# A change to a kernel

A Trainium2 kernel in raw Bass. Each change is traced through the code before it is run; then its result is given, and at the end why.

## The inputs

From the reference program:

~~~python
kernel_name = 'mk_gnn_resnorm_d2_gnn_r16_2f83c0'
~~~

The reference program's inputs, by name, type and shape:

~~~text
x: float32 [2500, 128]
src: int32 [82500]
dst: int32 [82500]
edge_attr_100: float32 [82500, 100]
edge_weight: float32 [82500]
L0_gnn_mlp_w1: float32 [6, 100, 128]
L0_gnn_mlp_b1: float32 [6, 128]
L0_gnn_mlp_w2: float32 [6, 128, 128]
L0_gnn_mlp_b2: float32 [6, 128]
L0_gnn_conv_w1: float32 [6, 128, 128]
L0_gnn_conv_w2: float32 [6, 128, 128]
L0_gnn_conv_b2: float32 [6, 128]
L0_gnn_lin_w: float32 [6, 128, 128]
L0_gnn_lin_b: float32 [6, 128]
L1_gnn_W1: float32 [3, 128, 128]
L1_gnn_b1: float32 [3, 128]
L1_gnn_W2: float32 [3, 128, 128]
L1_gnn_b2: float32 [3, 128]
L1_gnn_eps: float32 [3]
~~~

## The kernel

This version passes the check below. Parts that the changes do not touch are left out, as marked.

~~~python
import concourse.bass as bass
from concourse import mybir
from contextlib import ExitStack
import math
P = 128
N = 2500
E = 82500
F = 128
G = 100
L0 = 6
L1 = 3
TPG = 4
GE = TPG * P
S = 6
U = 18
Q = U // S
NG = -(-E // GE)
NIT = NG // U
assert NG % U == 0 and U % S == 0
EP = NG * GE
WIN = 32
KMAX = N // WIN + 1
CH = 512
NCH = -(-N // CH)
NP = NCH * CH
START_MAX = N
NCOL = N + WIN
NB = NP // P
BG = NG // (L0 * NIT)
BT = BG * TPG
assert BG * L0 * NIT == NG and BG == Q
COUNT_MAX = 255
CUTOFF = 10.0
# ... lines 34 to 44 stand in the diff
    table_d = nc.dram_tensor("node_table", [NP, F], f32, kind="Internal").ap()
    with ExitStack() as ctx:
        def sb(name, shape, dt=f32):
# ... lines 48 to 50 left out
        def sem(name):
            return ctx.enter_context(nc.semaphore(name))
        def slot_sems(name, n=S):
            return [sem(f"{name}{i}") for i in range(n)]
        hT = sb("hT", [P, NP])
        aggT = sb("aggT", [P, NP])
        ident = sb("ident", [P, P])
        mean_mat = sb("mean_mat", [P, P])
        ones3 = sb("ones3", [3, P], bf16)
        iota = sb("iota", [P, NP], i16)
        half = sb("half", [P, 1])
        half_pi = sb("half_pi", [P, 1])
        eps_col = sb("eps_col", [P, 1])
        edge_w = sb("edge_w", [P, EW_N])
        b1_ln2 = sb("b1_ln2", [P, 1])
        b2_row = sb("b2_row", [1, F])
        b2_rest = sb("b2_rest", [1, 2, F])
        b2_flat = sb("b2_flat", [1, 3, F], bf16)
        b2_parts = sb("b2_parts", [3, GE], bf16)
        node_w = sb("node_w", [P, NW_N])
        cb2_ln2 = sb("cb2_ln2", [P, 1])
        gin_w = sb("gin_w", [P, GW_N])
        eps1 = sb("eps1", [P, 1])
        rel = sb("rel", [P, NG * TPG])
        cut = sb("cut", [P, NG * TPG])
        base_f = sb("base_f", [P, NG])
        base_i = sb("base_i", [P, NG], i32)
        span_max = sb("span_max", [P, 1])
        span_i = sb("span_i", [P, 1], i32)
        span_s = sb("span_s", [P, 1], i32)
        passes = sb("passes", [P, 1], i32)
        counts = sb("counts", [P, NB + 1, NCOL], bf16)
        src_f = sb("src_f", [P, NG * TPG])
        scratch = counts[:, :, :].rearrange("p b n -> p (b n)").bitcast(f32)
        dst_i, src_i, len_raw, len_mask = (scratch[:, i * NG * TPG:(i + 1) * NG * TPG] for i in range(4))
        dst_i, src_i = dst_i.bitcast(i32), src_i.bitcast(i32)
        ends, ends_all, span = (scratch[:, (4 * TPG + 2 * i) * NG:(4 * TPG + min(2 * i + 2, 5)) * NG] for i in range(3))
        ends, ends_all = (t.rearrange("p (a g) -> p a g", a=2) for t in (ends, ends_all))
        src_hot = sb("src_hot", [P, 2, NP], bf16)
        dst_hot = sb("dst_hot", [P, 2, WIN], bf16)
# ... lines 91 to 95 left out
        attr_buf = sb("attr_buf", [P, S, GE])
        attr = attr_buf[0:G]
        xT = attr_buf[:, 0:NCH, :].rearrange("p c n -> p (c n)")
        idx = sb("idx", [P, S, TPG], i32)
        rows = sb("rows", [P, S, GE])
        stage = rows[:, 0:NCH, :]
        rel_now = sb("rel_now", [P, U * TPG])
# ... lines 103 to 108 stand in the diff
        msg = sb("msg", [P, 3, GE])
        onehot = sb("onehot", [P, 3, TPG, WIN])
        msg_flat = msg[:, :, :].rearrange("p b n -> p (b n)").bitcast(bf16)
        hi, mid, lo = parts = [src_hot[:, 0, :], src_hot[:, 1, :], msg_flat[:, 0:NP]]
        ps_h, ps_w, ps_a = (psum(name, 2) for name in ("ps_h", "ps_w", "ps_a"))
# ... lines 114 to 125 stand in the diff
        mm1_done, clamp_done, log_done, ssp_done = (slot_sems(s) for s in ("mm1_", "clamp_", "log_", "ssp_"))
        mm2_done, msg_done, hot_done, agg_done, add_done = (slot_sems(s) for s in
                                                            ("mm2_", "msg_", "hot_", "agg_", "add_"))
        exp_done = slot_sems("exp_")
        slices_set, win_set, count_slices = sem("slices_set"), sem("win_set"), sem("count_slices")
        tile_hot, tile_counted = slot_sems("tile_hot", TPG), slot_sems("tile_counted", TPG)
        count_added = sem("count_added")
        counts_ready = sem("counts_ready")
        hi_done, mid_done, lo_done, agg_sum, agg_in = (sem(s) for s in
            ("hi_done", "mid_done", "lo_done", "agg_sum", "agg_in"))
        proj_done, proj_copied = sem("proj_done"), sem("proj_copied")
        n_prod1, n_clamp, n_exp, n_act, n_ssp, n_prod2 = (sem(s) for s in
            ("n_prod1", "n_clamp", "n_exp", "n_act", "n_ssp", "n_prod2"))
        x_in = sem("x_in")
        h_done, agg_clear, z_done = sem("h_done"), sem("agg_clear"), sem("z_done")
        ln_sum, ln_mean, ln_dev, ln_sq, ln_var, ln_std, ln_inv, ln_done, ln_keep = (sem(s) for s in
            ("ln_sum", "ln_mean", "ln_dev", "ln_sq", "ln_var", "ln_std", "ln_inv", "ln_done", "ln_keep"))
        out_done = sem("out_done")
        gate = sem("gate")
        table_rows = table_d.rearrange("(c j p) f -> c p j f", j=CH // P, p=P)
        def load_passes(eng):
            eng.wait_ge(ready, 1)
            return eng.value_load(passes[0:1, 0:1], min_val=1, max_val=KMAX)
        class Uses:
            def __init__(self, eng, n):
                self.eng, self.n, self.regs = eng, n, {}
            def value(self, u, scale=1, prime=1):
                key = (u // S + prime, scale)
                if key not in self.regs:
                    self.regs[key] = self.eng.snap((self.n * Q + (key[0] + 1)) * scale)
                return self.regs[key]
            def wait(self, sems, u):
                self.eng.wait_ge(sems[u % S], self.value(u))
            def wait_count(self, sem, j):
                self.eng.wait_ge(sem, self.value(j * S))
            def wait_dma(self, sems, u, dmas=1):
                self.eng.wait_ge(sems[u % S], self.value(u, 16 * dmas, 0))
# ... lines 163 to 166 left out
        def load_most_edges(eng):
            eng.wait_ge(counts_ready, 1)
            return eng.value_load(most_edges_i[0:1, 0:1], min_val=0, max_val=COUNT_MAX + 1)
# ... lines 170 to 177 stand in the diff
                with sp.Fori(0, K) as k:
                    with sp.Fori(0, NIT) as it:
                        uses = Uses(sp, layer * (K * NIT) + k * NIT + it)
                        for u in range(U):
                            g = it * U + u
                            uses.wait(msg_done, u - S)
                            sp.dma_start(idx[:, u % S, :], src_d[bass.ds(g, 1)].rearrange("a p t -> (a p) t")
                                         ).then_inc(idx_in[u % S], 16)
                            if with_attr:
                                uses.wait(mm1_done, u - S)
# ... lines 188 to 194 stand in the diff
                             ).then_inc(edge_w_in, 16)
                sp.wait_ge(b2_split, layer * 5 + 5)
# ... lines 197 to 206 stand in the diff
                sp.wait_ge(gin_w_free, g + 1)
                sp.dma_start(gin_w[:, :], gin_w_d[bass.ds(g, 1)].rearrange("a p t -> (a p) t")
                             ).then_inc(gin_w_in, 16)
                with sp.If(most > COUNT_MAX):
# ... lines 211 to 229 stand in the diff
                        uses = Uses(pool, layer * (K * NIT) + k * NIT + it)
                        for u in range(U):
                            uses.wait_dma(idx_in, u)
                            uses.wait(msg_done, u - S)
                            pool.sem_inc(gate, 1)
                            for t in range(TPG):
                                pool.indirect_dma_start(
                                    out=rows[:, u % S, t * F:(t + 1) * F], out_offset=None, in_=table_d[:, :],
# ... lines 238 to 264 stand in the diff
                for t in range(TPG):
                    mm = pe.matmul(ps_a[u % 2][:, 0:WIN], source[:, t * F:(t + 1) * F], onehot[:, u % 3, t, :],
                                   start=(t == 0), stop=(t == TPG - 1))
                mm.then_inc(agg_done[u % S], 1)
            def count_tile(uses, q):
                j, t = q // TPG, q % TPG
# ... lines 271 to 273 left out
                for b in range(NB + 1):
                    src_side = src_hot[:, q % 2, b * P:(b + 1) * P] if b < NB else ones_mat[:, :]
                    mm = pe.matmul(ps_c[:, b * WIN:(b + 1) * WIN], src_side, dst_hot[:, q % 2, :],
                                   start=(t == 0 and b % (512 // WIN) == 0), stop=(t == TPG - 1),
# ... lines 278 to 292 stand in the diff
                                pe.matmul(ps_h[i % 2][:, :], edge_w[0:G, EW_W1:EW_W1 + F], attr[:, i % S, :],
                                          start=True, stop=True).then_inc(mm1_done[i % S], 1)
                            u = i - 2
                            if 0 <= u < U:
# ... lines 297 to 299 left out
                                for t in range(TPG):
                                    mm = pe.matmul(ps_w[u % 2][:, t * F:(t + 1) * F], hid[:, u % 3, t * P:(t + 1) * P],
                                                   edge_w[:, EW_W2:EW_W2 + F], start=False, stop=(t == TPG - 1))
                                mm.then_inc(mm2_done[u % S], 1)
                            u = i - 4
                            if u >= 0:
                                uses.wait(msg_done, u)
# ... lines 307 to 328 stand in the diff
                        pe.wait_ge(ln_sum, r * NCH + c + 1)
                        if c >= 2:
                            pe.wait_ge(ln_dev, r * NCH + c - 1)
                        pe.matmul(ps_h[c % 2][:, :], mean_mat[:, :], col(hT, c), start=True, stop=True
                                  ).then_inc(ln_mean, 1)
                    if c >= 1:
# ... lines 335 to 338 left out
                        pe.matmul(ps_w[d % 2][:, :], mean_mat[:, :], lg[:, d % 2, :], start=True, stop=True
                                  ).then_inc(ln_var, 1)
            layer_norm(0)
            pe.wait_ge(ln_done, NCH)
            most = load_most_edges(pe)
# ... lines 344 to 351 stand in the diff
                            uses = Uses(pe, (g + L0) * (K * NIT) + k * NIT + it)
                            for u in range(U):
                                uses.wait_dma(rows_in, u, TPG)
                                aggregate(uses, u, rows[:, u % S, :])
                with pe.Else():
                    for c in range(NCH):
                        for r, done in enumerate((hi_done, mid_done, lo_done)):
                            for b in range(NB):
                                if c == 0 and b % (CH // P) == 0:
# ... lines 361 to 367 stand in the diff
                                               counts[:, b, c * CH:c * CH + reached(c)],
                                               start=(r == 0 and b == 0), stop=(r == 2 and b == NB - 1))
                        mm.then_inc(agg_sum, 1)
                for c in range(NCH + 1):
                    if c < NCH:
                        pe.wait_ge(z_done, g * NCH + c + 1)
                        if c >= 2:
                            pe.wait_ge(n_act, (g + L0) * NCH + c - 1)
                        pe.matmul(ps_h[c % 2][:, :], gin_w[:, GW_W1:GW_W1 + F], xc[:, c % 2, :],
                                  start=True, stop=True).then_inc(n_prod1, 1)
                    if c >= 1:
# ... lines 379 to 412 stand in the diff
                        for u in range(U):
                            uses.wait(clamp_done, u)
                            act.activation(ex[:, u % 2, :], xc[:, u % 2, :], ACT.Exp).then_inc(exp_done[u % S], 1)
# ... lines 416 to 427 stand in the diff
                        act.wait_ge(ln_dev, r * NCH + c + 1)
                        if c >= 2:
                            act.wait_ge(ln_var, r * NCH + c - 1)
                        act.activation(lg[:, c % 2, :], col(hT, c), ACT.Square).then_inc(ln_sq, 1)
                    if c >= 1:
# ... lines 433 to 436 left out
                        act.activation(ex[:, d % 2, :], ps_w[d % 2][:, :], ACT.Sqrt, bias=eps_col[:, :]
                                       ).then_inc(ln_std, 1)
            layer_norm(0)
# ... lines 440 to 454 stand in the diff
                        act.wait_ge(agg_sum, g * NCH + c + 1)
                        act.copy(aggT[:, c * CH:c * CH + reached(c)], ps_t[c % 2][:, 0:reached(c)]
                                 ).then_inc(agg_in, 1)
                act.wait_ge(gin_w_in, g * 16 + 16)
                for c in range(NCH):
                    act.wait_ge(n_prod1, (g + L0) * NCH + c + 1)
                    if c >= 2:
                        act.wait_ge(n_prod2, (g + L0) * NCH + c - 1)
                    act.activation(hid[:, c % 2, :], ps_h[c % 2][:, :], ACT.Relu,
# ... lines 464 to 470 stand in the diff
                full = min((N - c * CH) // P, CH // P)
                act.dma_start(out_d[c * CH:c * CH + full * P, :].rearrange("(j p) f -> p j f", p=P),
                              stage[:, c, 0:full * F].rearrange("p (j f) -> p j f", f=F)).then_inc(out_done, 16)
                rest = min(N - c * CH, CH) - full * P
                if rest:
                    act.dma_start(out_d[c * CH + full * P:N, :], stage[0:rest, c, full * F:(full + 1) * F]
                                  ).then_inc(out_done, 16)
            act.wait_ge(out_done, 16 * (NCH + (1 if N % P else 0)))
        @block.vector
# ... lines 480 to 524 stand in the diff
                for t in range(TPG):
                    j = u * TPG + t
                    if factor:
                        op = dve.tensor_scalar(onehot[:, u % 3, t, :], win_now[:, :], rel_now[:, j:j + 1],
                                               cut_now[:, j:j + 1], ALU.is_equal, ALU.mult)
# ... lines 530 to 532 left out
                op.then_inc(hot_done[u % S], 1)
            def add_window(uses, u, it):
                start = dve.value_load(base_i[0:1, bass.ds(it * U + u, 1)], min_val=0, max_val=START_MAX)
                window = aggT[:, bass.ds(start, WIN)]
                uses.wait(agg_done, u)
                uses.wait(add_done, u - 1)
                dve.tensor_tensor(window, window, ps_a[u % 2][:, 0:WIN], ALU.add).then_inc(add_done[u % S], 1)
            def window_starts(k, turn):
                dve.tensor_copy(win_now[:, :], iota[:, bass.ds(k * WIN, WIN)]).then_inc(win_set, 1)
                dve.wait_ge(win_set, turn * 2 + 1)
                dve.tensor_scalar(base_i[:, :], base_f[:, :], win_now[:, 0:1], float(START_MAX), ALU.add, ALU.min
                                  ).then_inc(win_set, 1)
            def count_slices_now(b, n):
                dve.tensor_copy(rel_count[:, :], rel[:, bass.ds(b * BT, BT)]).then_inc(count_slices, 1)
                dve.tensor_copy(src_count[:, :], src_f[:, bass.ds(b * BT, BT)]).then_inc(count_slices, 1)
                dve.wait_ge(count_slices, n * 2 + 2)
            def count_hot(uses, q):
                before = q - 2
                uses.wait_count(tile_counted[before % TPG], before // TPG)
                dve.tensor_scalar(dst_hot[:, q % 2, :], win_now[:, :], rel_count[:, q:q + 1], None, ALU.is_equal)
                dve.tensor_scalar(src_hot[:, q % 2, :], iota[:, :], src_count[:, q:q + 1], None, ALU.is_equal
                                  ).then_inc(tile_hot[q % TPG], 1)
            def add_counts(uses, j, b):
                start = dve.value_load(base_i[0:1, bass.ds(b * BG + j, 1)], min_val=0, max_val=START_MAX)
                window = counts[:, :, bass.ds(start, WIN)]
                uses.wait_count(tile_counted[TPG - 1], j)
                uses.wait_count(count_added, j - 1)
                dve.tensor_tensor(window, window, ps_c.rearrange("p (b w) -> p b w", w=WIN), ALU.add
                                  ).then_inc(count_added, 1)
            def iteration_slices(it, n):
                dve.tensor_copy(rel_now[:, :], rel[:, bass.ds(it * (U * TPG), U * TPG)]).then_inc(slices_set, 1)
                dve.tensor_copy(cut_now[:, :], cut[:, bass.ds(it * (U * TPG), U * TPG)]).then_inc(slices_set, 1)
                dve.wait_ge(slices_set, n * 2 + 2)
            with dve.Fori(0, L0) as layer:
                dve.wait_ge(edge_w_in, layer * 32 + 32)
                dve.tensor_scalar(b1_ln2[:, :], edge_w[:, EW_B1:EW_B1 + 1], -LN2, None, ALU.add).then_inc(b1_set, 1)
                for r in range(3):
                    rest = b2_row[:, :] if r == 0 else b2_rest[:, r - 1, :]
                    dve.tensor_copy(b2_flat[:, r, :], rest).then_inc(b2_split, 1)
                    if r < 2:
                        dve.wait_ge(b2_split, layer * 5 + 2 * r + 1)
                        dve.tensor_tensor(b2_rest[:, r, :], rest, b2_flat[:, r, :], ALU.subtract).then_inc(b2_split, 1)
                        dve.wait_ge(b2_split, layer * 5 + 2 * r + 2)
                with dve.Fori(0, K) as k:
                    dve.wait_ge(b1_set, layer + 1)
                    dve.wait_ge(agg_clear, layer + 1)
                    window_starts(k, layer * K + k)
                    with dve.Fori(0, NIT) as it:
                        n = dve.snap(layer * (K * NIT) + k * NIT + it)
                        dve.wait_ge(win_set, (layer * K + k) * 2 + 2)
                        uses = Uses(dve, n)
                        iteration_slices(it, n)
                        counted = dve.snap(layer * NIT + it)
                        count_slices_now(counted, n)
                        for i in range(U + 5):
                            if i < U:
                                uses.wait(mm1_done, i)
                                dve.tensor_scalar(xc[:, i % 2, :], ps_h[i % 2][:, :], edge_w[:, EW_B1:EW_B1 + 1],
                                                  XCLAMP, ALU.add, ALU.min).then_inc(clamp_done[i % S], 1)
                            u = i - 1
                            if 0 <= u < U:
                                uses.wait(log_done, u)
                                dve.scalar_tensor_tensor(out=hid[:, u % 3, :], in0=ps_h[u % 2][:, :],
                                                         scalar=b1_ln2[:, :], in1=lg[:, u % 2, :],
                                                         op0=ALU.add, op1=ALU.max).then_inc(ssp_done[u % S], 1)
                            u = i - 3
                            if 0 <= u < U:
                                one_hot(u, True)
                                uses.wait(mm2_done, u)
                                uses.wait_dma(rows_in, u, TPG)
                                dve.tensor_tensor(msg[:, u % 3, :], ps_w[u % 2][:, :], rows[:, u % S, :], ALU.mult
                                                  ).then_inc(msg_done[u % S], 1)
# ... lines 605 to 608 left out
                            if i - 2 in COUNT_STEP and COUNT_STEP[i - 2] % TPG == TPG - 1:
                                add_counts(uses, COUNT_STEP[i - 2] // TPG, counted)
                dve.wait_ge(node_w_in, layer * 16 + 16)
                dve.tensor_scalar(cb2_ln2[:, :], node_w[:, NW_CB2:NW_CB2 + 1], -LN2, None, ALU.add
                                  ).then_inc(cb2_set, 1)
                dve.wait_ge(cb2_set, layer + 1)
                for c in range(NCH + 2):
                    if c < NCH:
                        dve.wait_ge(n_prod1, layer * NCH + c + 1)
                        dve.tensor_scalar(xc[:, c % 2, :], ps_h[c % 2][:, :], node_w[:, NW_CB2:NW_CB2 + 1],
                                          XCLAMP, ALU.add, ALU.min).then_inc(n_clamp, 1)
                    if 1 <= c <= NCH:
                        d = c - 1
                        dve.wait_ge(n_act, layer * NCH + d + 1)
                        dve.scalar_tensor_tensor(out=hid[:, d % 2, :], in0=ps_h[d % 2][:, :], scalar=cb2_ln2[:, :],
                                                 in1=lg[:, d % 2, :], op0=ALU.add, op1=ALU.max).then_inc(n_ssp, 1)
                    if c >= 2:
                        d = c - 2
                        dve.wait_ge(n_prod2, layer * NCH + d + 1)
# ... lines 628 to 634 stand in the diff
                for c in range(NCH):
                    dve.tensor_tensor(col(hT, c), col(hT, c), col(xT, c), ALU.add).then_inc(ln_sum, 1)
                for c in range(NCH + 2):
                    if c < NCH:
                        dve.wait_ge(ln_mean, r * NCH + c + 1)
                        dve.tensor_tensor(col(hT, c), col(hT, c), ps_h[c % 2][:, :], ALU.subtract
                                          ).then_inc(ln_dev, 1)
                    if c >= 2:
                        d = c - 2
                        dve.wait_ge(ln_std, r * NCH + d + 1)
                        dve.reciprocal(ex[:, d % 2, :], ex[:, d % 2, :]).then_inc(ln_inv, 1)
                        dve.wait_ge(ln_inv, r * NCH + d + 1)
                        dve.tensor_tensor(col(hT, d), col(hT, d), ex[:, d % 2, :], ALU.mult).then_inc(ln_done, 1)
                        if keep:
                            dve.wait_ge(ln_done, r * NCH + d + 1)
                            dve.tensor_copy(col(xT, d), col(hT, d)).then_inc(ln_keep, 1)
            uses = Uses(dve, L0 * (K * NIT))
            uses.wait_count(count_added, -1)
            dve.tensor_reduce(most_edges[:, :], counts[:, NB, 0:N], AX.X, ALU.max).then_inc(pre, 1)
            dve.wait_ge(pre, 18)
            dve.tensor_scalar(most_edges_i[:, :], most_edges[:, :], float(COUNT_MAX + 1), None, ALU.min
                              ).then_inc(counts_ready, 1)
            dve.wait_ge(x_in, 16)
            layer_norm(0, True)
            dve.wait_ge(ln_keep, NCH)
            most = load_most_edges(dve)
            with dve.Fori(0, L1) as g:
                dve.wait_ge(gin_w_in, g * 16 + 16)
                dve.tensor_scalar(eps1[:, :], gin_w[:, GW_EPS:GW_EPS + 1], 1.0, None, ALU.add).then_inc(eps1_set, 1)
                with dve.If(most > COUNT_MAX):
                    with dve.Fori(0, K) as k:
                        dve.wait_ge(eps1_set, g + 1)
                        dve.wait_ge(agg_clear, g + (L0 + 1))
                        window_starts(k, (g + L0) * K + k)
                        with dve.Fori(0, NIT) as it:
                            n = dve.snap((g + L0) * (K * NIT) + k * NIT + it)
                            dve.wait_ge(win_set, ((g + L0) * K + k) * 2 + 2)
                            uses = Uses(dve, n)
                            iteration_slices(it, n)
                            for i in range(U + 1):
                                if i < U:
                                    one_hot(i, False)
                                if i >= 1:
                                    add_window(uses, i - 1, it)
                                    dve.sem_inc(msg_done[(i - 1) % S], 1)
                with dve.Else():
                    for c in range(NCH + 1):
                        if c < NCH:
                            dve.wait_ge(hi_done, g * NCH + c + 1)
                            dve.tensor_tensor(stage[:, c, :], ps_t[c % 2], col(hi, c), ALU.subtract
                                              ).then_inc(proj_copied, 1)
                        if c >= 1:
                            dve.wait_ge(mid_done, g * NCH + c)
                            dve.tensor_tensor(col(lo, c - 1), stage[:, c - 1, :],
                                              col(mid, c - 1), ALU.subtract).then_inc(lo_done, 1)
                for c in range(NCH + 2):
                    if c < NCH:
                        dve.wait_ge(eps1_set, g + 1)
                        dve.wait_ge(agg_in, g * NCH + c + 1)
                        if c >= 2:
                            dve.wait_ge(n_prod1, (g + L0) * NCH + c - 1)
                        dve.scalar_tensor_tensor(out=xc[:, c % 2, :], in0=col(hT, c), scalar=eps1[:, :],
                                                 in1=col(aggT, c), op0=ALU.mult, op1=ALU.add).then_inc(z_done, 1)
                    if c >= 2:
                        d = c - 2
# ... lines 700 to 706 stand in the diff
def kernel(x, src, dst, edge_attr_100, edge_weight, L0_gnn_mlp_w1, L0_gnn_mlp_b1, L0_gnn_mlp_w2, L0_gnn_mlp_b2,
           L0_gnn_conv_w1, L0_gnn_conv_w2, L0_gnn_conv_b2, L0_gnn_lin_w, L0_gnn_lin_b,
           L1_gnn_W1, L1_gnn_b1, L1_gnn_W2, L1_gnn_b2, L1_gnn_eps):
    import numpy as np
    import concourse.bacc as bacc
    from concourse.bass_utils import run_bass_kernel_spmd
    def arr(a):
        return np.asarray(a)
    def padded(a, n, value=0):
        return np.concatenate([a, np.full((n - a.shape[0],) + a.shape[1:], value, a.dtype)])
    def by_column(a):
        return np.ascontiguousarray(a.reshape(NG * TPG, P).T)
    xT = np.ascontiguousarray(padded(arr(x), NP).T)
    src_g = np.ascontiguousarray(padded(arr(src), EP).reshape(NG, TPG, P).transpose(0, 2, 1))
    src_c = by_column(padded(arr(src), EP))
    dst_c = by_column(padded(arr(dst), EP, N))
    ew_c = by_column(padded(arr(edge_weight), EP))
# ... lines 724 to 732 stand in the diff
                            arr(L1_gnn_b2)[:, :, None], eps], axis=2)
    ident = np.eye(P, dtype=np.float32)
    iota = np.ascontiguousarray(np.broadcast_to(np.arange(NP, dtype=np.int16), (P, NP)))
# ... lines 736 to 742 stand in the diff
    out = nc.dram_tensor("out", (N, F), mybir.dt.float32, kind="ExternalOutput").ap()
    gnn_program(nc, *args, out)
    return run_bass_kernel_spmd(nc, [arrays], core_ids=[0]).results[0]["out"]
~~~

## The check

Each version is built for the chip and then run in the instruction-level simulator with its race detector on. The run must end, and the outputs must be finite and agree with the reference within bounds. A version can fail by a data race, a semaphore race, a deadlock, NaN or inf, wrong values, a read of memory that it has not written, or a refusal by the build. The simulator fills memory that was never written with NaN and refuses most reads of bytes that still belong to an earlier tile.

## Change 1, to the kernel above

~~~diff
--- before.py
+++ after.py
@@ -34,11 +34,11 @@
 LN2 = math.log(2.0)
 XCLAMP = 40.0
 LN_EPS = 1e-5
-EW_W1, EW_W2, EW_CW1, EW_B1, EW_N = 0, F, 2 * F, 3 * F, 3 * F + 1
-NW_CW2, NW_LIN, NW_CB2, NW_LB, NW_N = 0, F, 2 * F, 2 * F + 1, 2 * F + 2
+EW_W1, EW_W2, EW_B1, EW_N = 0, F, 2 * F, 2 * F + 1
+NW_CW2, NW_LIN, NW_NEXT, NW_CB2, NW_LB, NW_N = 0, F, 2 * F, 3 * F, 3 * F + 1, 3 * F + 2
 GW_W1, GW_W2, GW_B1, GW_B2, GW_EPS, GW_N = 0, F, 2 * F, 2 * F + 1, 2 * F + 2, 2 * F + 3
 COUNT_STEP = {1 + q + 2 * (q // TPG): q for q in range(BT)}
-def gnn_program(nc, xT_d, src_d, srcc_d, dst_d, ew_d, attr_d, edge_w_d, b2_d, node_w_d, gin_w_d, ident_d, iota_d, out_d):
+def gnn_program(nc, xT_d, src_d, srcc_d, dst_d, ew_d, attr_d, edge_w_d, b2_d, first_w_d, node_w_d, gin_w_d, ident_d, iota_d, out_d):
     f32, i32, bf16, i16 = mybir.dt.float32, mybir.dt.int32, mybir.dt.bfloat16, mybir.dt.int16
     ACT, ALU, AX = mybir.ActivationFunctionType, mybir.AluOpType, mybir.AxisListType
     RMAX = bass.bass_isa.ReduceOp.max
@@ -103,6 +103,7 @@
         cut_now = sb("cut_now", [P, U * TPG])
         win_now = sb("win_now", [P, WIN])
         xc = sb("xc", [P, 2, GE])
+        first_w = xc[:, 1, 0:F]
         ex = sb("ex", [P, 2, GE])
         lg = sb("lg", [P, 2, GE])
         hid = sb("hid", [P, 3, GE])
@@ -114,12 +115,12 @@
         ps_pair = ctx.enter_context(nc.psum_tensor("ps_pair", [P, 1024], f32))
         ps_t = [ps_pair[:, 0:512], ps_pair[:, 512:1024]]
         ps_c = ps_pair[:, 0:(NB + 1) * WIN]
-        consts_in, consts_set = sem("consts_in"), sem("consts_set")
+        dst_in, first_in, consts_in, consts_set = sem("dst_in"), sem("first_in"), sem("consts_in"), sem("consts_set")
         pre = sem("pre")
         ends_reduced, cosine_done, ready = sem("ends_reduced"), sem("cosine_done"), sem("ready")
         edge_w_in, node_w_in, gin_w_in = sem("edge_w_in"), sem("node_w_in"), sem("gin_w_in")
         b2_split, b2_in = sem("b2_split"), sem("b2_in")
-        edge_w_free, node_w_free, gin_w_free = sem("edge_w_free"), sem("node_w_free"), sem("gin_w_free")
+        node_w_free, gin_w_free = sem("node_w_free"), sem("gin_w_free")
         b1_set, cb2_set, eps1_set = sem("b1_set"), sem("cb2_set"), sem("eps1_set")
         table_in = slot_sems("table_in", NCH)
         attr_in, idx_in, rows_in = slot_sems("attr_in"), slot_sems("idx_in"), slot_sems("rows_in")
@@ -170,8 +171,10 @@
         block = ctx.enter_context(nc.Block())
         @block.sync
         def _(sp):
-            for t, s in ((dst_i, dst_d), (len_raw, ew_d), (hT, xT_d), (ident, ident_d), (iota, iota_d),
-                         (src_i, srcc_d)):
+            sp.dma_start(dst_i, dst_d).then_inc(dst_in, 16)
+            sp.dma_start(first_w, first_w_d).then_inc(first_in, 16)
+            sp.dma_start(hT[:, :], xT_d).then_inc(first_in, 16)
+            for t, s in ((len_raw, ew_d), (src_i, srcc_d), (ident, ident_d), (iota, iota_d)):
                 sp.dma_start(t[:, :], s).then_inc(consts_in, 16)
             K = load_passes(sp)
             def edge_loads(layer, with_attr):
@@ -188,7 +191,7 @@
                                 sp.dma_start(attr[:, u % S, :], attr_d[bass.ds(g, 1)].rearrange("a p t -> (a p) t")
                                              ).then_inc(attr_in[u % S], 16)
             with sp.Fori(0, L0) as layer:
-                sp.wait_ge(edge_w_free, layer + 1)
+                sp.wait_ge(add_done[(U - 1) % S], layer * (K * (NIT * Q)) + 1)
                 sp.dma_start(edge_w[:, :], edge_w_d[bass.ds(layer, 1)].rearrange("a p t -> (a p) t")
                              ).then_inc(edge_w_in, 16)
                 sp.dma_start(b2_row[:, :], b2_d[bass.ds(layer, 1)].rearrange("a p t -> (a p) t")
@@ -197,10 +200,11 @@
                 for t in range(TPG):
                     sp.dma_start(b2_parts[:, t * F:(t + 1) * F], b2_flat[0:1, :, :]).then_inc(b2_in, 16)
                 sp.wait_ge(node_w_free, layer + 1)
+                sp.wait_ge(proj_done, layer * NCH + NCH)
                 sp.dma_start(node_w[:, :], node_w_d[bass.ds(layer, 1)].rearrange("a p t -> (a p) t")
                              ).then_inc(node_w_in, 16)
                 edge_loads(layer, True)
-            sp.wait_ge(edge_w_free, L0 + 1)
+            sp.wait_ge(add_done[(U - 1) % S], L0 * (K * (NIT * Q)) + 1)
             sp.dma_start(xT, xT_d).then_inc(x_in, 16)
             most = load_most_edges(sp)
             with sp.Fori(0, L1) as g:
@@ -211,19 +215,19 @@
                     edge_loads(L0 + g, False)
         @block.gpsimd
         def _(pool):
-            pool.memset(mean_mat[:, :], 1.0 / F).then_inc(consts_set, 1)
+            pool.memset(half_pi[:, :], math.pi / 2).then_inc(consts_set, 1)
+            pool.memset(half[:, :], 0.5).then_inc(consts_set, 1)
             pool.memset(ones3[:, :], 1.0).then_inc(consts_set, 1)
             pool.memset(ones_mat[:, :], 1.0).then_inc(consts_set, 1)
-            pool.memset(half[:, :], 0.5).then_inc(consts_set, 1)
-            pool.memset(half_pi[:, :], math.pi / 2).then_inc(consts_set, 1)
+            pool.memset(mean_mat[:, :], 1.0 / F).then_inc(consts_set, 1)
             pool.memset(eps_col[:, :], LN_EPS).then_inc(consts_set, 1)
             pool.wait_ge(pre, 3)
             pool.partition_all_reduce(ends_all[:, :, :].rearrange("p a g -> p (a g)"),
                                       ends[:, :, :].rearrange("p a g -> p (a g)"), P, RMAX).then_inc(ends_reduced, 1)
             K = load_passes(pool)
-            def gather(layer):
+            def gather(layer, tables):
                 for c in range(NCH):
-                    pool.wait_ge(table_in[c], layer * 16 + 16)
+                    pool.wait_ge(table_in[c], tables * 16)
                     pool.sem_inc(gate, 1)
                 with pool.Fori(0, K) as k:
                     with pool.Fori(0, NIT) as it:
@@ -238,27 +242,27 @@
                                     in_offset=bass.IndirectOffsetOnAxis(ap=idx[:, u % S, t:t + 1], axis=0),
                                 ).then_inc(rows_in[u % S], 16)
             with pool.Fori(0, L0) as layer:
-                gather(layer)
+                gather(layer, layer + 1)
             most = load_most_edges(pool)
             with pool.If(most > COUNT_MAX):
                 with pool.Fori(L0, L0 + L1) as layer:
-                    gather(layer)
+                    gather(layer, layer + 2)
         @block.tensor
         def _(pe):
-            pe.sem_inc(edge_w_free, 1)
-            pe.sem_inc(node_w_free, 1)
-            pe.sem_inc(gin_w_free, 1)
             for s in mm1_done + mm2_done + agg_done + tile_counted:
                 pe.sem_inc(s, 1)
-            pe.wait_ge(consts_in, 16 * 6)
-            pe.wait_ge(consts_set, 6)
-            K = load_passes(pe)
             def project(c, m, copied):
                 pe.wait_ge(proj_copied, copied)
                 for j in range(CH // P):
                     mm = pe.matmul(ps_t[c % 2][:, j * P:(j + 1) * P], hT[:, c * CH + j * P:c * CH + (j + 1) * P],
                                    m, start=True, stop=True)
                 mm.then_inc(proj_done, 1)
+            pe.wait_ge(first_in, 32)
+            for c in range(NCH):
+                project(c, first_w, c + 1)
+            pe.wait_ge(consts_in, 16 * 4)
+            pe.wait_ge(consts_set, 6)
+            K = load_passes(pe)
             def aggregate(uses, u, source):
                 uses.wait(hot_done, u)
                 uses.wait(add_done, u - 2)
@@ -278,15 +282,13 @@
                                    skip_group_check=True)
                 mm.then_inc(tile_counted[t], 1)
             with pe.Fori(0, L0) as layer:
-                pe.wait_ge(edge_w_in, layer * 32 + 32)
-                pe.wait_ge(b2_in, layer * (16 * TPG) + 16 * TPG)
-                for c in range(NCH):
-                    pe.wait_ge(h_done, layer * NCH + NCH)
-                    project(c, edge_w[:, EW_CW1:EW_CW1 + F], layer * NCH + c + 1)
                 with pe.Fori(0, K) as k:
                     with pe.Fori(0, NIT) as it:
                         uses = Uses(pe, layer * (K * NIT) + k * NIT + it)
                         for i in range(U + 4):
+                            if i == 0:
+                                pe.wait_ge(edge_w_in, layer * 32 + 32)
+                                pe.wait_ge(b2_in, layer * (16 * TPG) + 16 * TPG)
                             if i < U:
                                 uses.wait_dma(attr_in, i)
                                 uses.wait(ssp_done, i - 2)
@@ -307,22 +309,25 @@
                                 aggregate(uses, u, msg[:, u % 3, :])
                             if i - 1 in COUNT_STEP:
                                 count_tile(uses, COUNT_STEP[i - 1])
-                pe.sem_inc(edge_w_free, 1)
                 pe.wait_ge(node_w_in, layer * 16 + 16)
                 pe.wait_ge(add_done[(U - 1) % S], (layer + 1) * (K * (NIT * Q)) + 1)
-                for c in range(NCH + 1):
+                for c in range(NCH + 2):
                     if c < NCH:
                         if c >= 2:
                             pe.wait_ge(n_ssp, layer * NCH + c - 1)
                         pe.matmul(ps_h[c % 2][:, :], node_w[:, NW_CW2:NW_CW2 + F], col(aggT, c),
                                   start=True, stop=True).then_inc(n_prod1, 1)
-                    if c >= 1:
-                        d = c - 1
+                    d = c - 1
+                    if 0 <= d < NCH:
                         pe.wait_ge(n_ssp, layer * NCH + d + 1)
                         if d >= 2:
-                            pe.wait_ge(h_done, layer * NCH + NCH + d - 1)
+                            pe.wait_ge(h_done, layer * NCH + d - 1)
                         pe.matmul(ps_w[d % 2][:, :], node_w[:, NW_LIN:NW_LIN + F], hid[:, d % 2, :],
                                   start=True, stop=True).then_inc(n_prod2, 1)
+                    d = c - 2
+                    if d >= 0:
+                        pe.wait_ge(h_done, layer * NCH + d + 1)
+                        project(d, node_w[:, NW_NEXT:NW_NEXT + F], layer * NCH + NCH + d + 1)
             def layer_norm(r):
                 for c in range(NCH + 1):
                     if c < NCH:
@@ -344,8 +349,8 @@
             with pe.Fori(0, L1) as g:
                 pe.wait_ge(gin_w_in, g * 16 + 16)
                 for c in range(NCH):
-                    pe.wait_ge(h_done, g * NCH + (L0 + 1) * NCH)
-                    project(c, ident[:, :], g * NCH + L0 * NCH + c + 1)
+                    pe.wait_ge(h_done, g * NCH + L0 * NCH)
+                    project(c, ident[:, :], g * NCH + (L0 + 1) * NCH + c + 1)
                 with pe.If(most > COUNT_MAX):
                     with pe.Fori(0, K) as k:
                         with pe.Fori(0, NIT) as it:
@@ -361,7 +366,7 @@
                                     pe.wait_ge(done, g * NCH + b // (CH // P) + 1)
                                 if r == 0 and b == 0:
                                     if c < 2:
-                                        pe.wait_ge(proj_copied, g * NCH + (L0 + 1) * NCH + 2)
+                                        pe.wait_ge(proj_copied, g * NCH + (L0 + 2) * NCH + 2)
                                     else:
                                         pe.wait_ge(agg_in, g * NCH + c - 1)
                                 mm = pe.matmul(ps_t[c % 2][:, 0:reached(c)], parts[r][:, b * P:(b + 1) * P],
@@ -379,34 +384,34 @@
                         d = c - 1
                         pe.wait_ge(n_act, (g + L0) * NCH + d + 1)
                         if d >= 2:
-                            pe.wait_ge(h_done, (g + L0) * NCH + NCH + d - 1)
+                            pe.wait_ge(h_done, (g + L0) * NCH + d - 1)
                         pe.matmul(ps_w[d % 2][:, :], gin_w[:, GW_W2:GW_W2 + F], hid[:, d % 2, :],
                                   start=True, stop=True).then_inc(n_prod2, 1)
             layer_norm(1)
             for c in range(NCH):
                 pe.wait_ge(ln_done, NCH + c + 1)
-                project(c, ident[:, :], (L0 + L1) * NCH + c + 1)
+                project(c, ident[:, :], (L0 + L1 + 1) * NCH + c + 1)
         @block.scalar
         def _(act):
             act.preload_act_table_set("natural_log_exp_and_others")
             act.sem_inc(proj_copied, 2)
             for s in exp_done + log_done:
                 act.sem_inc(s, 1)
+            def project(table, c):
+                act.wait_ge(proj_done, table * NCH + c + 1)
+                act.copy(stage[:, c, :], ps_t[c % 2]).then_inc(proj_copied, 1)
+                act.wait_ge(proj_copied, table * NCH + c + 3)
+                act.dma_start(table_rows[c], stage[:, c, :].rearrange("p (j f) -> p j f", f=F)
+                              ).then_inc(table_in[c], 16)
+            for c in range(NCH):
+                project(0, c)
             act.wait_ge(consts_set, 6)
             act.wait_ge(pre, 4)
             act.activation(cut[:, :], cut[:, :], ACT.Sin, bias=half_pi[:, :], scale=-math.pi / CUTOFF
                            ).then_inc(cosine_done, 1)
+            act.preload_act_table_set("natural_log_exp_and_others")
             K = load_passes(act)
-            def project(layer):
-                for c in range(NCH):
-                    act.wait_ge(proj_done, layer * NCH + c + 1)
-                    act.copy(stage[:, c, :], ps_t[c % 2]).then_inc(proj_copied, 1)
-                    act.wait_ge(proj_copied, layer * NCH + c + 3)
-                    act.dma_start(table_rows[c], stage[:, c, :].rearrange("p (j f) -> p j f", f=F)
-                                  ).then_inc(table_in[c], 16)
             with act.Fori(0, L0) as layer:
-                act.preload_act_table_set("natural_log_exp_and_others")
-                project(layer)
                 with act.Fori(0, K) as k:
                     with act.Fori(0, NIT) as it:
                         uses = Uses(act, layer * (K * NIT) + k * NIT + it)
@@ -416,12 +421,17 @@
                             uses.wait(exp_done, u)
                             act.activation(lg[:, u % 2, :], ex[:, u % 2, :], ACT.Ln, bias=half[:, :], scale=0.5
                                            ).then_inc(log_done[u % S], 1)
-                for c in range(NCH):
-                    act.wait_ge(n_clamp, layer * NCH + c + 1)
-                    act.activation(ex[:, c % 2, :], xc[:, c % 2, :], ACT.Exp).then_inc(n_exp, 1)
-                    act.wait_ge(n_exp, layer * NCH + c + 1)
-                    act.activation(lg[:, c % 2, :], ex[:, c % 2, :], ACT.Ln, bias=half[:, :], scale=0.5
-                                   ).then_inc(n_act, 1)
+                for c in range(NCH + 2):
+                    if c < NCH:
+                        act.wait_ge(n_clamp, layer * NCH + c + 1)
+                        act.activation(ex[:, c % 2, :], xc[:, c % 2, :], ACT.Exp).then_inc(n_exp, 1)
+                        act.wait_ge(n_exp, layer * NCH + c + 1)
+                        act.activation(lg[:, c % 2, :], ex[:, c % 2, :], ACT.Ln, bias=half[:, :], scale=0.5
+                                       ).then_inc(n_act, 1)
+                    if c >= 2:
+                        project(layer + 1, c - 2)
+            for c in range(NCH):
+                act.wait_ge(table_in[c], 16 * (L0 + 1))
             def layer_norm(r):
                 for c in range(NCH + 1):
                     if c < NCH:
@@ -440,15 +450,16 @@
             most = load_most_edges(act)
             with act.Fori(0, L1) as g:
                 with act.If(most > COUNT_MAX):
-                    project(g + L0)
+                    for c in range(NCH):
+                        project(g + (L0 + 1), c)
                     act.sem_inc(agg_in, NCH)
                 with act.Else():
                     for c in range(NCH + 1):
                         if c < NCH:
-                            act.wait_ge(proj_done, (g + L0) * NCH + c + 1)
+                            act.wait_ge(proj_done, (g + (L0 + 1)) * NCH + c + 1)
                             act.copy(col(hi, c), ps_t[c % 2]).then_inc(hi_done, 1)
                         if c >= 1:
-                            act.wait_ge(proj_copied, (g + L0) * NCH + c + 2)
+                            act.wait_ge(proj_copied, (g + (L0 + 1)) * NCH + c + 2)
                             act.copy(col(mid, c - 1), stage[:, c - 1, :]).then_inc(mid_done, 1)
                     act.wait_ge(agg_clear, g + (L0 + 1))
                     for c in range(NCH):
@@ -464,7 +475,7 @@
                                    bias=gin_w[:, GW_B1:GW_B1 + 1]).then_inc(n_act, 1)
             layer_norm(1)
             for c in range(NCH):
-                done = (L0 + L1) * NCH + c
+                done = (L0 + L1 + 1) * NCH + c
                 act.wait_ge(proj_done, done + 1)
                 act.copy(stage[:, c, :], ps_t[c % 2]).then_inc(proj_copied, 1)
                 act.wait_ge(proj_copied, done + 3)
@@ -480,45 +491,46 @@
         def _(dve):
             for s in clamp_done + ssp_done + msg_done + hot_done + add_done + tile_hot + [count_added]:
                 dve.sem_inc(s, 1)
-            dve.wait_ge(consts_in, 16 * 6)
+            dve.sem_inc(node_w_free, 1)
+            dve.sem_inc(gin_w_free, 1)
+            dve.wait_ge(dst_in, 16)
             dst_f = rel
-            dve.tensor_copy(dst_f[:, :], dst_i[:, :]).then_inc(pre, 1)
+            dve.tensor_copy(dst_f[:, :], dst_i).then_inc(pre, 1)
             dve.wait_ge(pre, 1)
             grouped = dst_f[:, :].rearrange("p (g t) -> p g t", t=TPG)
             dve.tensor_reduce(base_f[:, :], grouped, AX.X, ALU.min)
             dve.tensor_reduce(ends[:, 1, :], grouped, AX.X, ALU.max).then_inc(pre, 1)
             dve.wait_ge(pre, 2)
             dve.tensor_scalar(ends[:, 0, :], base_f[:, :], -1.0, None, ALU.mult).then_inc(pre, 1)
-            dve.tensor_scalar(cut[:, :], len_raw[:, :], 0.0, CUTOFF, ALU.max, ALU.min).then_inc(pre, 1)
-            dve.tensor_scalar(len_mask[:, :], len_raw[:, :], 0.0, None, ALU.is_ge).then_inc(pre, 1)
-            dve.wait_ge(pre, 5)
-            dve.scalar_tensor_tensor(out=len_raw[:, :], in0=len_raw[:, :], scalar=CUTOFF, in1=len_mask[:, :],
+            dve.wait_ge(consts_in, 16 * 4)
+            dve.tensor_scalar(cut[:, :], len_raw, 0.0, CUTOFF, ALU.max, ALU.min).then_inc(pre, 1)
+            dve.tensor_scalar(len_mask, len_raw, 0.0, None, ALU.is_ge).then_inc(pre, 1)
+            dve.tensor_copy(src_f[:, :], src_i).then_inc(pre, 1)
+            dve.wait_ge(ends_reduced, 1)
+            dve.tensor_scalar(base_f[:, :], ends_all[:, 0, :], -1.0, None, ALU.mult).then_inc(pre, 1)
+            dve.tensor_tensor(span, ends_all[:, 0, :], ends_all[:, 1, :], ALU.add).then_inc(pre, 1)
+            dve.wait_ge(pre, 8)
+            dve.tensor_reduce(span_max[:, :], span, AX.X, ALU.max).then_inc(pre, 1)
+            dve.wait_ge(pre, 9)
+            dve.tensor_copy(span_i[:, :], span_max[:, :]).then_inc(pre, 1)
+            dve.wait_ge(pre, 10)
+            dve.tensor_scalar(span_s[:, :], span_i[:, :], WIN.bit_length() - 1, None, ALU.arith_shift_right
+                              ).then_inc(pre, 1)
+            dve.wait_ge(pre, 11)
+            dve.tensor_scalar(passes[:, :], span_s[:, :], 1.0, None, ALU.add).then_inc(pre, 1)
+            dve.wait_ge(pre, 12)
+            dve.sem_inc(ready, 1)
+            dve.tensor_tensor(grouped, grouped, base_f[:, :].unsqueeze(2).broadcast_to([P, NG, TPG]),
+                              ALU.subtract).then_inc(pre, 1)
+            dve.scalar_tensor_tensor(out=len_raw, in0=len_raw, scalar=CUTOFF, in1=len_mask,
                                      op0=ALU.is_le, op1=ALU.mult).then_inc(pre, 1)
             dve.wait_ge(cosine_done, 1)
             dve.tensor_scalar(cut[:, :], cut[:, :], 1.0, 0.5, ALU.add, ALU.mult).then_inc(pre, 1)
-            dve.wait_ge(pre, 7)
-            dve.tensor_tensor(cut[:, :], cut[:, :], len_raw[:, :], ALU.mult).then_inc(pre, 1)
-            dve.wait_ge(ends_reduced, 1)
-            dve.tensor_scalar(base_f[:, :], ends_all[:, 0, :], -1.0, None, ALU.mult).then_inc(pre, 1)
-            dve.tensor_tensor(span[:, :], ends_all[:, 0, :], ends_all[:, 1, :], ALU.add).then_inc(pre, 1)
-            dve.wait_ge(pre, 10)
-            dve.tensor_copy(src_f[:, :], src_i[:, :]).then_inc(pre, 1)
-            dve.tensor_tensor(grouped, grouped, base_f[:, :].unsqueeze(2).broadcast_to([P, NG, TPG]),
-                              ALU.subtract).then_inc(pre, 1)
-            dve.tensor_reduce(span_max[:, :], span[:, :], AX.X, ALU.max).then_inc(pre, 1)
-            dve.wait_ge(pre, 13)
-            dve.tensor_copy(span_i[:, :], span_max[:, :]).then_inc(pre, 1)
-            dve.wait_ge(pre, 14)
-            dve.tensor_scalar(span_s[:, :], span_i[:, :], WIN.bit_length() - 1, None, ALU.arith_shift_right
-                              ).then_inc(pre, 1)
             dve.wait_ge(pre, 15)
-            dve.tensor_scalar(passes[:, :], span_s[:, :], 1.0, None, ALU.add).then_inc(pre, 1)
+            dve.tensor_tensor(cut[:, :], cut[:, :], len_raw, ALU.mult).then_inc(pre, 1)
             dve.memset(aggT[:, :], 0.0).then_inc(agg_clear, 1)
             dve.wait_ge(pre, 16)
-            dve.wait_ge(agg_clear, 1)
-            dve.sem_inc(h_done, NCH)
-            dve.sem_inc(ready, 1)
-            dve.memset(counts[:, :, :], 0.0).then_inc(pre, 1)
+            dve.memset(scratch, 0.0).then_inc(pre, 1)
             dve.wait_ge(pre, 17)
             K = load_passes(dve)
             def one_hot(u, factor):
@@ -628,7 +640,7 @@
                         dve.scalar_tensor_tensor(out=col(hT, d), in0=ps_w[d % 2][:, :],
                                                  scalar=node_w[:, NW_LB:NW_LB + 1], in1=col(hT, d),
                                                  op0=ALU.add, op1=ALU.add).then_inc(h_done, 1)
-                dve.wait_ge(h_done, layer * NCH + 2 * NCH)
+                dve.wait_ge(h_done, layer * NCH + NCH)
                 dve.sem_inc(node_w_free, 1)
                 dve.memset(aggT[:, :], 0.0).then_inc(agg_clear, 1)
             def layer_norm(r, keep):
@@ -700,7 +712,7 @@
                         dve.wait_ge(n_prod2, (g + L0) * NCH + d + 1)
                         dve.tensor_scalar(col(hT, d), ps_w[d % 2][:, :], gin_w[:, GW_B2:GW_B2 + 1], None, ALU.add
                                           ).then_inc(h_done, 1)
-                dve.wait_ge(h_done, (g + L0 + 2) * NCH)
+                dve.wait_ge(h_done, (g + L0 + 1) * NCH)
                 dve.sem_inc(gin_w_free, 1)
                 dve.memset(aggT[:, :], 0.0).then_inc(agg_clear, 1)
             layer_norm(1, False)
@@ -724,9 +736,11 @@
     attr = np.ascontiguousarray(padded(arr(edge_attr_100), EP).reshape(NG, GE, G).transpose(0, 2, 1))
     w1 = np.zeros((L0, P, F), np.float32)
     w1[:, :G] = arr(L0_gnn_mlp_w1)
-    edge_w = np.concatenate([w1, arr(L0_gnn_mlp_w2), arr(L0_gnn_conv_w1), arr(L0_gnn_mlp_b1)[:, :, None]], axis=2)
+    edge_w = np.concatenate([w1, arr(L0_gnn_mlp_w2), arr(L0_gnn_mlp_b1)[:, :, None]], axis=2)
+    first_w = np.ascontiguousarray(arr(L0_gnn_conv_w1)[0])
+    next_w = np.roll(arr(L0_gnn_conv_w1), -1, axis=0)
     b2_row = np.ascontiguousarray(arr(L0_gnn_mlp_b2)[:, None, :])
-    node_w = np.concatenate([arr(L0_gnn_conv_w2), arr(L0_gnn_lin_w), arr(L0_gnn_conv_b2)[:, :, None],
+    node_w = np.concatenate([arr(L0_gnn_conv_w2), arr(L0_gnn_lin_w), next_w, arr(L0_gnn_conv_b2)[:, :, None],
                              arr(L0_gnn_lin_b)[:, :, None]], axis=2)
     eps = np.ascontiguousarray(np.broadcast_to(arr(L1_gnn_eps)[:, None, None], (L1, P, 1)))
     gin_w = np.concatenate([arr(L1_gnn_W1), arr(L1_gnn_W2), arr(L1_gnn_b1)[:, :, None],
@@ -736,7 +750,7 @@
     nc = bacc.Bacc("TRN2", target_bir_lowering=False, num_devices=1)
     arrays, args = {}, []
     for name, a in (("xT", xT), ("src", src_g), ("src_by_column", src_c), ("dst", dst_c), ("edge_len", ew_c), ("attr", attr),
-                    ("edge_w", edge_w), ("b2_row", b2_row), ("node_w", node_w), ("gin_w", gin_w),
+                    ("edge_w", edge_w), ("b2_row", b2_row), ("first_w", first_w), ("node_w", node_w), ("gin_w", gin_w),
                     ("ident", ident), ("iota", iota)):
         arrays[f"in_{name}"] = a
         args.append(nc.dram_tensor(f"in_{name}", a.shape, mybir.dt.from_np(a.dtype), kind="ExternalInput").ap())
~~~

### Trace

1. The hunks, in order.
- Constants: `conv_w1` leaves `edge_w` (width 257). `node_w` gains `NW_NEXT` (width 386).
- `first_w = xc[:, 1, 0:F]` is an alias. `dst_in` and `first_in` are added, `edge_w_free` goes.
- SP: loads are reordered and `consts_in` counts 4. The `edge_w` reload and the xT reload wait on `add_done[5]`. The `node_w` reload also waits on `proj_done`.
- Pool: memsets are reordered and `gather` takes a table count.
- PE: the first projection runs at start. The others run inside the node loop, at c-2, reading `hT`.
- ACT: `project(table, c)` is per chunk, with a wait on `table_in` after the layers.
- DVE: the prologue is reordered and the `h_done` priming is removed.
- Host: `first_w`, and `next_w` rolled by one layer.

2. Constants: NG=162, NIT=9, Q=3, NCH=5, NP=2560, K passes. DVE, prologue counts of `pre`: dst copy 1, max 2, negated min 3, cut 4, mask 5, src 6, base 7, span 8, span_max 9, span_i 10, span_s 11, passes 12, grouped 13, len_raw 14, cut 15, product 16, memset 17, `most_edges` 18. Pool waits 3 and ACT waits 4, which match the ends and the clamp. The wait for 18 matches the reduce.

3. Does the scratch memset overtake a reader? `dve.wait_ge(pre, 16)` follows the last read of `len_raw`; Pool's reduction over `ends` is behind `ends_reduced`. The new order holds. The removed wait on `agg_clear` 1 is covered by `dve.wait_ge(agg_clear, layer + 1)` before the edge passes. Six Pool memsets still carry `consts_set`, so 6 is right. `iota` is among the four loads that DVE waits for at 64.

4. `first_w`: SP's DMA writes xc slot 1; PE reads it after `first_in` 32 (two DMAs, full count). The first other writer is the DVE clamp at i=1, behind `uses.wait(mm1_done, 1)`. That increment comes from a PE matmul later than the projections, and by the Trainium skill's tensor engine page matmuls complete in program order. The bytes are safe.

5. `proj_copied` is primed with 2. At start c=0,1 need 1,2; c=2 needs 3, meaning chunk 0 copied. In layer 0, d=0 needs 6, four copies, while the bank's previous user was chunk 4, the fifth copy. Is bank 0 still being read? Between them lies the edge loop: `ssp_done` needs `log_done`, which ACT issues after its five copies, each followed by its own `proj_copied` wait. The count is loose but the order is there. For d=2 the threshold 8 means six copies, so chunk 0 of this series is out.

6. `ps_c` shares the two banks with `ps_t`. The count tiles begin at i=2, after PE's wait for `ssp_done` of u=0, itself behind ACT's copies. At the layer's end, project waits `h_done`, which DVE raises after its last `add_counts`. No overlap in the banks.

7. Node loop progress. PE at c=2 issues cw2(2), lin(1), then `pe.wait_ge(h_done, layer * NCH + d + 1)` with d=0. DVE's c=2 trip needs `n_prod1` 3, `n_act` 2 and `n_prod2` 1, all issued or produced. ACT runs exp/ln of chunk 2 before project(0). The last trips c=5,6 issue lin(4), project(3), then project(4). There is no cycle.

8. Reloads. `add_done[5]` rises 3 per iteration, 27K per layer, primed 1, so SP's threshold is the layer's last window add. Every mm2 reading `edge_w` precedes the aggregate that feeds that add. For `node_w`, layer 1's load needs `proj_done` 10, all of layer 0's NEXT projections. Neither buffer is overwritten under a reader.

9. `stage` aliases `rows`. The next series' copies follow `h_done`, after DVE has consumed all rows. The next gather waits `table_in` at 16*(layer+1), the full DMA count for each chunk. After layer 5 the table count is 7, and the L1 gather asks for layer+2 = 8 after one more project. These numbers agree. `next_w` for layer 5 is layer 0's weight, giving a table that nothing reads.

10. That extra series in layer 5 still reads `hT`. In earlier layers the next write of `hT` comes after a full edge loop whose `mm1_done` follows the projections on PE. After layer 5 the next write is DVE's `dve.tensor_tensor(col(hT, c), col(hT, c), col(xT, c), ALU.add).then_inc(ln_sum, 1)`. Which wait orders it after PE's reads?

11. DVE waits between its last `h_done` and that write: `h_done` 30 (its own increments), `count_added` (its own), `pre` 18 (its own), and `x_in` 16. `x_in` comes from SP's xT DMA, issued after `add_done[5]` reached its last value. SP's latest `proj_done` wait was in layer 5: `layer * NCH + NCH` = 30, the series of layer 4. The layer 5 series ends at 35, and only ACT waits for those counts. So none of DVE's waits names the layer 5 series directly.

12. Indirect order through `n_prod2`: DVE's h chunk 4 waits `n_prod2` 30, raised by lin(4) at PE's c=5. PE order is lin(3), project(2) at c=4, then lin(4), project(3) at c=5, project(4) at c=6. Hence project(0..2) are ordered before the adds, but project(3) and project(4) come after lin(4) with no event back to DVE. Project(4) even needs h chunk 4 and `proj_copied` 35, an ACT copy, so it may run late.

13. The pair is therefore PE reading `hT` columns 1536 to 2559 as the stationary operand, against DVE's add on chunks 3 and 4. DVE does a memset of 2560 words and a reduce first, so PE probably finishes earlier in time, but that is duration and not order. The overview page of the Trainium skill says engines run in parallel and order only through semaphores. ACT's added `table_in` wait does not reach DVE before the adds; ACT's first signal to DVE afterwards is `ln_std`, after the adds.

14. Remaining places: the `h_done` thresholds in L1 (30+5g for PE, 35+5g for DVE) fit the removed priming, and `proj_done` (g+7)*5 fits the added series. In the Else branch DVE's `stage` write is behind `hi_done`, after ACT's `table_in` wait.

15. Ranking: the prologue, counters, banks and aliases hold. The one open access is the last layer's unused projection reading `hT` chunks 3 and 4 while DVE may begin the residual add. It is unordered on every schedule, and its values feed nothing, so the expected sign is a race report rather than wrong numbers. The residual doubt is whether the timing gap hides it from the detector.

Verdict before the run: it fails with a data race (chance of passing: 14 in 100).

### Result

The version failed with a data race.

~~~text
RaceCondition: Single-core race (core 0)
WRITE(hT) without proper synchronization with prior op READ(hT) which is PE instruction #23521, but this WRITE is only synchronized with PE instructions through #23520.
Prior Instruction I-2066 :  PE Matmult wait:S[proj_copied]>=R[PE_tmp_2063] out=[dt.float32@ps_pair_set+512:[[1024, 128], [1, 128]]] in=[dt.float32@node_w_set+256:[[386, 128], [1, 128]], dt.float32@hT_set+1536:[[2560, 128], [1, 128]]] start_tensor_calc=True stop_tensor_calc=True tile_size=(128, 128) tile_position=(0, 0) 
Current Instruction I-4211 : DVE TensorTensor out=[dt.float32@hT_set+1536:[[2560, 128], [1, 512]]] in=[dt.float32@hT_set+1536:[[2560, 128], [1, 512]], dt.float32@attr_buf_set+1536:[[3072, 128], [1, 512]]] op=AluOpType.add  update:S[ln_sum]++1
~~~

## Trying a fix

Steps 10 to 13 found this fault. The read at hT+1536 is the first matmul of project(3) in layer 5, PE #23521; the DVE add I-4211 on the same chunk is ordered only through #23520, likely lin(4). A DVE wait for proj_done 35 must precede the residual adds.

~~~diff
--- before.py
+++ after.py
@@ -668,4 +668,5 @@
                               ).then_inc(counts_ready, 1)
             dve.wait_ge(x_in, 16)
+            dve.wait_ge(proj_done, (L0 + 1) * NCH)
             layer_norm(0, True)
             dve.wait_ge(ln_keep, NCH)
~~~

Seven series of five increments make 35, and the last is raised by project(4), so both late readers of hT lie before the wait. PE reaches 35 using h_done 30 and ACT copies, neither of which needs a later DVE instruction, so no cycle arises. Later proj_done increments follow on PE in order. The remaining risk is a fault elsewhere that this report hid, in the left-out lines or the moved prologue. Chance of passing: 88 in 100.

The patched version passed the check.

The pass confirms that a wait for all 35 increments closes the race, and that no second fault showed; the patched version was not run on a chip. It cures the fault. It gives up an overlap: the adds of chunks 0 to 2, already ordered through `n_prod2`, now also wait for `project(4)`. The same wait in SP before `sp.dma_start(xT, xT_d)` would reach DVE through `x_in`, but would hold the load back too.

## Why change 1 failed

The rule comes from the check's own message: a write must be synchronized with the prior read. The Trainium skill's overview adds that engines order only through semaphores.

Before the change each layer's projection stood at the head of its trip, ahead of that layer's edge matmuls and node products on PE. DVE's waits for those covered the reads of `hT`, and layer 5 had no projection behind its last node product.

On a chip the race is real, but by the code the outputs would not suffer (not run): that projection uses the rolled weight of layer 0, its table is read by nobody, and PE's read leaves DVE's write intact.

The trace in hindsight. Step 12 decided it, and steps 10, 11 and 13 hold with it. Recounted: 25 + 4 + 1 = 30 for `n_prod2`, 5 + 25 = 30 for SP's last `proj_done` wait, 5 + 30 = 35 for the full series. The result settles the doubt left in step 15: the checker judges order by semaphores, so the timing gap from the memset and the reduce hid nothing. Step 13's view that PE probably finishes earlier was not tested. The patched version passed with the other synchronization unchanged.

To carry over. When work is moved from a loop's start to the end of the previous trip, check the last trip separately: the next writer of its inputs is then code after the loop, and the waits that ordered earlier trips may not reach it, even if the extra result is unused.
